# A change to a kernel

A Trainium2 kernel in raw Bass for eight cores. Each change is traced through the code before it is run; then its result is given, and at the end why.

## The inputs

From the reference program:

~~~python
kernel_name = 'mk_sandwich_d1_jaxref_1024_47e4a7'
def setup_inputs(seed: int = 0):
    np.random.seed(seed)
    _w = jnp.asarray
    def _L0_attn_setup():
        import jax, jax.numpy as jnp
        import numpy as np
        DIM = 1024
        HEADS = 16
        DIM_HEAD = 64
        B, S = (4, 2048)
        key = jax.random.key(seed)
        ks = jax.random.split(key, 6)
        sd = 1.0 / np.sqrt(DIM)
        return {'latents': jax.random.normal(ks[0], (B, S, DIM), dtype=jnp.float32), 'ln_gamma': jnp.ones((DIM,), dtype=jnp.float32), 'ln_beta': jnp.zeros((DIM,), dtype=jnp.float32), 'Wq': jax.random.normal(ks[1], (DIM, HEADS * DIM_HEAD), dtype=jnp.float32) * sd, 'Wk': jax.random.normal(ks[2], (DIM, HEADS * DIM_HEAD), dtype=jnp.float32) * sd, 'Wv': jax.random.normal(ks[3], (DIM, HEADS * DIM_HEAD), dtype=jnp.float32) * sd, 'Wo': jax.random.normal(ks[4], (HEADS * DIM_HEAD, DIM), dtype=jnp.float32) * sd}
    _L0_attn_in = _L0_attn_setup()
    def _L0_ffn_setup():
        import jax, jax.numpy as jnp
        import numpy as np
        DIM = 1024
        def _reference_tuple_inner(x, W_r, W_k, W_v, mu_r, mu_k):
            B, T, C = x.shape
            x_prev = jnp.concatenate([jnp.zeros((B, 1, C), x.dtype), x[:, :-1, :]], axis=1)
            xr = mu_r * x + (1.0 - mu_r) * x_prev
            xk = mu_k * x + (1.0 - mu_k) * x_prev
            r = jax.nn.sigmoid(jnp.einsum('btc,dc->btd', xr, W_r))
            k = jnp.einsum('btc,dc->btd', xk, W_k)
            k_act = jnp.square(jax.nn.relu(k))
            out = r * jnp.einsum('btc,dc->btd', k_act, W_v)
            new_state = x[:, -1, :]
            return (out, new_state)
        key = jax.random.key(seed)
        ks = jax.random.split(key, 6)
        B, T, C = (8, 2048, DIM)
        x = jax.random.normal(ks[0], (B, T, C), dtype=jnp.float32)
        s = 1.0 / np.sqrt(C)
        W_r = jax.random.uniform(ks[1], (C, C), jnp.float32, -s, s)
        W_k = jax.random.uniform(ks[2], (C, C), jnp.float32, -s, s)
        W_v = jax.random.uniform(ks[3], (C, C), jnp.float32, -s, s)
        mu_r = jax.random.uniform(ks[4], (C,), jnp.float32)
        mu_k = jax.random.uniform(ks[5], (C,), jnp.float32)
        return {'x': x, 'W_r': W_r, 'W_k': W_k, 'W_v': W_v, 'mu_r': mu_r, 'mu_k': mu_k}
    _L0_ffn_in = _L0_ffn_setup()
    _d = {
        "L0_attn_latents": _L0_attn_in["latents"],
        "L0_attn_ln_gamma": _L0_attn_in["ln_gamma"],
        "L0_attn_ln_beta": _L0_attn_in["ln_beta"],
        "L0_attn_Wq": _L0_attn_in["Wq"],
        "L0_attn_Wk": _L0_attn_in["Wk"],
        "L0_attn_Wv": _L0_attn_in["Wv"],
        "L0_attn_Wo": _L0_attn_in["Wo"],
        "L0_ffn_W_r": _L0_ffn_in["W_r"],
        "L0_ffn_W_k": _L0_ffn_in["W_k"],
        "L0_ffn_W_v": _L0_ffn_in["W_v"],
        "L0_ffn_mu_r": _L0_ffn_in["mu_r"],
        "L0_ffn_mu_k": _L0_ffn_in["mu_k"],
    }
    _x0 = _d["L0_attn_latents"]
    _d["L0_attn_latents"] = jax.random.normal(jax.random.fold_in(jax.random.key(seed), 1), (8, 4096, 1024), dtype=_x0.dtype)
    del _x0
    return _d
~~~

## The kernel

This version passes the check below. Parts that the changes do not touch are left out, as marked.

~~~python
import itertools
import numpy as np
from contextlib import ExitStack
import concourse.bass as bass
import concourse.mybir as mybir
from concourse.bass_utils import run_bass_kernel_spmd
F32 = mybir.dt.float32
BF16 = mybir.dt.bfloat16
AF = mybir.ActivationFunctionType
ALU = mybir.AluOpType
AX = mybir.AxisListType
EPS = 1e-5
def build_nc(S=4096, D=1024, H=16, dh=64):
    CT = D // 128
    NT = S // 128
    QC = S // 512
    KT = S // 128
    NP = H // 2
    EC = D // 512
    NPAIR = QC * NP
# ... lines 21 to 24 left out
    x_h = nc.dram_tensor("x", [S, D], F32, kind="ExternalInput").ap()
# ... lines 26 to 35 left out
    wb_h = {n: nc.dram_tensor(n + "_b", [D, D], BF16, kind="Internal").ap()
            for n in ("wo", "wrt", "wkt", "wvt")}
    x1_h = nc.dram_tensor("x1_h", [S, D], F32, kind="Internal").ap()
    with ExitStack() as top:
        E = top.enter_context
        def sem(name):
            return E(nc.semaphore(name))
        def sems(name, n):
            return [E(nc.semaphore(name + str(i))) for i in range(n)]
        d_const = sem("d_const")
        d_x = sems("d_x", 4)
        d_win = {n: sem("d_" + n) for n in ("wk", "wq", "wv")}
        d_wb = sem("d_wb")
        d_kqs = sems("d_kqs", NP)
# ... lines 50 to 55 stand in the diff
        d_out = sems("d_out", 2)
        s_ident = sem("s_ident")
        s_stat = sem("s_stat")
# ... lines 59 to 77 left out
        s_exp = sem("s_exp")
        s_av1 = sem("s_av1")
        s_av = sem("s_av")
        s_oev = sem("s_oev")
        s_bct = sem("s_bct")
        s_rec = sem("s_rec")
# ... lines 84 to 89 stand in the diff
        s_x1 = sem("s_x1")
        s_var2 = sem("s_var2")
        s_rs2 = sem("s_rs2")
        s_xn = sem("s_xn")
        s_mix = sem("s_mix")
        s_kact = sem("s_kact")
        s_var3 = sem("s_var3")
# ... lines 97 to 99 left out
        P = E(ExitStack()).enter_context
        ident_sb = P(nc.sbuf_tensor("ident_sb", [128, 128], BF16))
# ... lines 102 to 108 left out
        st_sb = [P(nc.sbuf_tensor(f"st{i}", [128, 12], F32)) for i in range(2)]
        mv_sb = [P(nc.sbuf_tensor(f"mv{i}", [128, 2], F32)) for i in range(2)]
        rs_sb = [P(nc.sbuf_tensor(f"rs{i}", [128, 1], F32)) for i in range(2)]
        mv1_sb = [P(nc.sbuf_tensor(f"mv1_{i}", [128, 2], F32)) for i in range(2)]
        rs1_sb = [P(nc.sbuf_tensor(f"rs1_{i}", [128, 1], F32)) for i in range(2)]
        mv2_sb = [P(nc.sbuf_tensor(f"mv2_{i}", [128, 2], F32)) for i in range(2)]
# ... lines 115 to 123 stand in the diff
        rec_sb = P(nc.sbuf_tensor("rec_sb", [32, 32], F32))
        bc_sb = P(nc.sbuf_tensor("bc_sb", [64, 1024], F32))
        at_sb = P(nc.sbuf_tensor("at_sb", [128, 2 * NP * 512], BF16))
        start = ExitStack()
        A = start.enter_context
# ... lines 129 to 132 left out
        betr_sb = A(nc.sbuf_tensor("betr_sb", [128, CT * 128], BF16))
        bqk_sb = A(nc.sbuf_tensor("bqk_sb", [128, 2 * NP], F32))
        bvb_sb = A(nc.sbuf_tensor("bvb_sb", [128, D], F32))
        w_sb = {n: A(nc.sbuf_tensor(n + "_sb", [128, CT * D], BF16)) for n in ("wk", "wq", "wv")}
        x_sb = A(nc.sbuf_tensor("x_sb", [128, 4 * D], F32))
        xa_sb = A(nc.sbuf_tensor("xa_sb", [128, 4 * D], BF16))
        xT_sb = A(nc.sbuf_tensor("xT_sb", [128, 2 * CT * 512], BF16))
# ... lines 140 to 147 left out
        ps_pj = A(nc.psum_tensor("ps_pj", [128, 2048], F32))
        ps_t = [A(nc.psum_tensor(f"ps_t{i}", [128, 1024], BF16)) for i in range(2)]
        ps_f = A(nc.psum_tensor("ps_f", [128, 512], F32))
        ps_n = A(nc.psum_tensor("ps_n", [128, 512], F32))
        start.close()
        wr_sb = P(nc.sbuf_tensor("wr_sb", [128, 2 * CT * D], BF16))
        xnT_sb = P(nc.sbuf_tensor("xnT_sb", [128, CT * 514], BF16))
        xrT_sb = P(nc.sbuf_tensor("xrT_sb", [128, CT * 512], BF16))
        xkT_sb = P(nc.sbuf_tensor("xkT_sb", [128, CT * 512], BF16))
        dm_sb = P(nc.sbuf_tensor("dm_sb", [128, 2 * 512], BF16))
        kact_sb = P(nc.sbuf_tensor("kact_sb", [128, CT * 512], BF16))
        k1_sb = P(nc.sbuf_tensor("k1_sb", [128, 2 * 512], BF16))
        rt_sb = P(nc.sbuf_tensor("rt_sb", [128, 4 * D], BF16))
        orow_sb = P(nc.sbuf_tensor("orow_sb", [128, 2 * D], F32))
        grow_sb = P(nc.sbuf_tensor("grow_sb", [128, 2 * D], F32))
# ... lines 163 to 168 stand in the diff
        alias.close()
        ps_bg = P(nc.psum_tensor("ps_bg", [128, 1024], F32))
        ps_o = P(nc.psum_tensor("ps_o", [128, 1024], F32))
        def landed(n, ring, size=16):
            return size * (n // ring + 1)
        def exp_n(idx, kt):
            return idx * KT + kt + 1
        UNITS = 3 * NP
        NUNIT = QC * UNITS
        TAIL = ([("o", j) for j in range(4)] + [("v", 0), ("v", 1)] + [("t", j) for j in range(4)]
                + [("v", 2), ("v", 3)] + [("r", j) for j in range(4)] + [("k", j) for j in range(4)])
        FIRST = dict(zip(TAIL, (12, 26, 40, 54, 68, 82, 97, 100, 103, 106, 108, 122, 136, 150, 164, 178,
                                192, 206, 220, 234)))
        WIDTH = 11
# ... lines 183 to 194 stand in the diff
            for (kind, j), first in FIRST.items():
                if kind == "t" and k == first:
                    found += [(kind, j, c) for c in range(CT)]
                elif kind != "t" and first <= k < first + WIDTH:
# ... lines 199 to 208 left out
        halves_at = {n: [] for n in range(KT + 3)}
        for j in range(KT):
            halves_at[first_half(j)].append((j, False))
# ... lines 212 to 217 stand in the diff
            for i in range(NT):
                if i >= 4:
                    e.wait_ge(s_xa, i - 3)
                e.dma_start(out=x_sb[:, i % 4 * D:(i % 4 + 1) * D],
                            in_=x_h[i * 128:(i + 1) * 128, :]).then_inc(d_x[i % 4], 16)
            def kv_load(idx):
                qc, pj, sl = idx // NP, idx % NP, idx % 2
                if idx >= 2:
                    e.wait_ge(s_av, idx - 1)
                e.dma_start(out=q_sb[:, sl * 512:(sl + 1) * 512],
                            in_=qt_h[pj * 128:(pj + 1) * 128, qc * 512:(qc + 1) * 512]).then_inc(d_kv[sl], 16)
                e.dma_start(out=kT_sb[:, sl * S:(sl + 1) * S],
                            in_=kt_h[pj * 128:(pj + 1) * 128, :]).then_inc(d_kv[sl], 16)
                e.dma_start(out=v_sb[:, sl * KT * VW:(sl + 1) * KT * VW], in_=v_h[pj]).then_inc(d_kv[sl], 16)
            def w_load(name, slot):
# ... lines 233 to 242 stand in the diff
                if t >= 2:
                    e.wait_ge(s_out, t - 1)
                e.dma_start(out=x1c_sb[:, t % 2 * D:(t % 2 + 1) * D],
                            in_=x1_h[t * 128:(t + 1) * 128, :]).then_inc(d_x1c[t % 2], 16)
            for o in range(NP):
                e.wait_ge(d_kqs[o], 16 * 2 * QC)
            for s in range(2):
                e.wait_ge(d_vs[s], 16 * (QC // 2))
            kv_load(0)
            for idx in range(NPAIR):
                qc, pj = idx // NP, idx % NP
                ch = qc - 1
# ... lines 255 to 270 left out
                if pj == 3 and ch >= 1:
                    x1c_load(4 * (ch - 1) + 2)
                    x1c_load(4 * (ch - 1) + 3)
                if pj == 5 and ch >= 0:
                    if ch >= 1:
                        bg_done(e, "v", ch - 1, 3)
                    w_load("wkt", 1)
                if pj == 7:
                    if ch >= 0:
                        bg_done(e, "r", ch, 3)
                    else:
# ... lines 282 to 307 stand in the diff
            e.memset(identf_sb[:], 1.0).then_inc(s_ident, 1)
            e.wait_ge(s_ident, 1)
            e.affine_select(ident_sb[:], identf_sb[:], [[-1, 128]], ALU.is_equal, 0.0, base=0,
# ... lines 311 to 317 left out
            def rstd(t, mv, rs, scale, eps, ready, done):
# ... lines 319 to 321 left out
                e.tensor_tensor(rs[t % 2][:], rs[t % 2][:], mhalf_sb[:], ALU.pow).then_inc(done, 1)
# ... lines 323 to 329 left out
            for n in range(QC):
                for u in range(UNITS):
# ... lines 332 to 343 left out
                    e.tensor_tensor(sq_sb[:, o * 512:(o + 1) * 512], kq_sb[:, o * 512:(o + 1) * 512],
                                    kq_sb[:, o * 512:(o + 1) * 512], ALU.mult).then_inc(s_sq, 1)
            e.wait_ge(s_prod, 1)
            e.tensor_tensor(root_sb[:], prod_sb[:], phalf_sb[:], ALU.pow).then_inc(s_root, 1)
# ... lines 348 to 358 stand in the diff
                rstd(t, mv2_sb, rs2_sb, 1.0, EPS, s_var2, s_rs2)
            def rstd3(t):
                rstd(t, mv3_sb, rs3_sb, 1.0, 4 * EPS, s_var3, s_rs3)
            for qc in range(1, QC):
                ch = qc - 1
                for k in range(NK):
                    if due("o", k, 1) is not None:
                        rstd1(4 * ch + due("o", k, 1))
                    if due("o", k, 5) is not None:
                        rstd2(4 * ch + due("o", k, 5))
                        x1_store(4 * ch + due("o", k, 5))
# ... lines 370 to 386 stand in the diff
            e.memset(mhalf_sb[:], -0.5)
            e.memset(phalf_sb[:], 0.5)
            e.memset(ps_n[:], 0.0)
            e.memset(stage_sb[64:96, :], 1.0)
# ... lines 391 to 405 stand in the diff
                    e.wait_ge(s_tr, t - 3)
                o = t % 4 * D
                e.tensor_scalar(xa_sb[:, o:o + D], x_sb[:, o:o + D], mv_sb[t % 2][:, 0:1], rs_sb[t % 2][:],
                                ALU.subtract, ALU.mult).then_inc(s_xa, 1)
            def take_tile(t):
                e.wait_ge(s_tr, t + 1)
                xo = t // 4 % 2 * CT * 512
                e.tensor_copy(xT_sb[:, xo:xo + CT * 512].rearrange("p (c s) -> p c s", s=512)
# ... lines 414 to 432 left out
            for n in range(QC):
                for u in range(UNITS):
                    unit, o = n * UNITS + u, u % NP
                    bank = ps_pj[:, unit % 4 * 512:(unit % 4 + 1) * 512]
# ... lines 437 to 441 left out
                    if n == 0 and u == 2 * NP:
                        for ec in range(EC):
                            e.wait_ge(s_fold_mm, 3 + ec)
                            e.tensor_copy(bvb_sb[:, ec * 512:(ec + 1) * 512], ps_f[:]).then_inc(s_fold, 1)
# ... lines 446 to 455 left out
                    else:
                        it, ec = o // EC, o % EC
                        if o == 0 and n >= 2:
                            e.wait_ge(d_vs[n % 2], landed(n - 2, 2))
                        vo = n % 2 * NP * 4 * VW
                        e.tensor_tensor(
# ... lines 462 to 465 left out
                            ALU.add).then_inc(s_pjv, 1)
# ... lines 467 to 486 left out
            for half in range(2):
                e.tensor_scalar(spread_sb[:, half * 4:(half + 1) * 4], ident_sb[:, 0:128:32],
                                root_sb[:, half:half + 1], -0.125, ALU.mult, ALU.mult).then_inc(s_spread, 1)
            e.wait_ge(s_bias_mm, 1)
            e.tensor_copy(bias_sb[:], ps_f[:, 0:NP]).then_inc(s_bias, 1)
            def pair_out(idx):
                if idx >= 1:
                    e.wait_ge(s_at, idx)
                e.wait_ge(s_av, idx + 1)
                e.tensor_copy(stage_sb[0:65, :], ps_o[0:65, :]).then_inc(s_oev, 1)
# ... lines 497 to 506 left out
            def pair_back(half):
                e.transpose(bc_sb[half * 32:(half + 1) * 32, :], turn_sb[:])
            def pair_norm(idx, r2):
                ao = (idx // NP % 2 * NP + idx % NP) * 512
                if r2 == 0:
                    e.drain()
                mult = e.tensor_tensor(at_sb[r2 * 64:(r2 + 1) * 64, ao:ao + 512], stage_sb[0:64, r2 * 512:(r2 + 1) * 512],
# ... lines 514 to 541 stand in the diff
                cols = xnT_sb[:].rearrange("p (c s) -> p c s", s=514)
                if ch == 0:
                    e.memset(cols[:, :, 1:2], 0.0)
                else:
                    e.tensor_copy(cols[:, :, 1:2], cols[:, :, 513:514])
                e.drain()
            def mix(c):
# ... lines 549 to 551 left out
                e.tensor_sub(dm, xnT_sb[:, a:a + 512], xnT_sb[:, b:b + 512])
                e.drain()
                e.scalar_tensor_tensor(xrT_sb[:, c * 512:(c + 1) * 512], dm, mur_sb[:, c:c + 1],
                                       xnT_sb[:, b:b + 512], ALU.mult, ALU.add)
# ... lines 556 to 568 stand in the diff
                e.tensor_copy(orow_sb[:, t % 2 * D:(t % 2 + 1) * D], ps_bg[:]).then_inc(s_bgfree, 1)
            def take_t(t):
                bg_done(e, "t", t // 4, t % 4)
                g = t % 4
                e.tensor_copy(xnT_sb[:].rearrange("p (c s) -> p c s", s=514)[:, :, 2 + g * 128:2 + (g + 1) * 128],
                              ps_tb[:].rearrange("p (c s) -> p c s", s=128)).then_inc(s_bgfree, 1)
            def take_k(ch, j):
                bg_done(e, "k", ch, j)
                if ch or j:
                    e.wait_ge(s_kact, 4 * ch + j)
                e.tensor_scalar_max(k1_sb[:], ps_bg[:], 0.0).then_inc(s_bgfree, 1)
            def square_k(j):
                e.drain()
                e.tensor_mul(kact_sb[:, j * 1024:(j + 1) * 1024], k1_sb[:], k1_sb[:]).then_inc(s_kact, 1)
            def take_v(t):
# ... lines 584 to 591 stand in the diff
                    take_o(t0 + due("o", k, 1))
                if ch >= 1 and due("v", k, 1) is not None:
                    take_v(t1 + due("v", k, 1))
                if due("k", k, 1) is not None:
                    take_k(ch, due("k", k, 1))
                if k == FIRST["t", 0]:
                    seam(ch)
                if due("t", k, 1) is not None:
                    take_t(t0 + due("t", k, 1))
# ... lines 601 to 632 left out
            pair_out(NPAIR - 1)
            pair_turn()
            pair_wide()
            pair_back(0)
# ... lines 637 to 669 stand in the diff
                    unit, o = n * UNITS + u, u % NP
                    if u < 2 * NP:
                        e.wait_ge(s_pjv, unit + 1)
# ... lines 673 to 680 left out
            def tanh(t):
                ch, j = t // 4, t % 4
                bg_done(e, "r", ch, j)
                if j == 0 and ch >= 1:
                    bg_done(e, "v", ch - 1, 3)
                    e.wait_ge(s_var3, 4 * ch)
                e.activation(rt_sb[:, j * D:(j + 1) * D], ps_bg[:], AF.Tanh, scale=0.5).then_inc(s_bgfree, 1)
            for qc in range(QC):
                for k in range(NK):
                    kt, idx = k % KT, qc * NP + k // KT
                    e.wait_ge(s_sct, exp_n(idx, kt))
                    if idx == 0 and kt == 0:
                        e.wait_ge(s_bias, 1)
                    bp, eo = kt % 2 * 1024, (idx * KT + kt) % RING * 1024
                    e.activation(exp_sb[:, eo:eo + 1024], ps_sc[:, bp:bp + 1024], AF.Exp,
# ... lines 696 to 703 stand in the diff
                if t >= 2:
                    e.wait_ge(s_trv, t - 1)
                for c in range(CT):
                    xo = t % 4 * D + c * 128
                    mm = e.transpose(ps_t[t % 2][:, c * 128:(c + 1) * 128], xa_sb[:, xo:xo + 128], ident_sb[:])
                mm.then_inc(s_tr, 1)
# ... lines 710 to 722 left out
            for n in range(QC):
                xo = n % 2 * CT * 512
                for u in range(UNITS):
                    unit, o = n * UNITS + u, u % NP
                    name = ("wk", "wq", "wv")[u // NP]
                    if n == 0 and u in (0, NP):
                        e.wait_ge(d_win[name], 16 * CT)
                        for j in range(NP):
                            for c in range(CT):
                                mm = e.matmul(ps_f[:, u + j:u + j + 1],
                                              w_sb[name][:, c * D + j * 128:c * D + (j + 1) * 128],
                                              betb_sb[:, c:c + 1], start=(c == 0), stop=(c == CT - 1))
                        mm.then_inc(s_fold_mm, 1)
                        e.wait_ge(s_fold, (u // NP + 1) * CT)
                    if n == 0 and u == 2 * NP:
                        e.wait_ge(d_win[name], 16 * CT)
                        for ec in range(EC):
                            if ec:
                                e.wait_ge(s_fold, 2 * CT + ec)
                            for c in range(CT):
                                mm = e.matmul(ps_f[:], betr_sb[:, c * 128:(c + 1) * 128],
                                              w_sb[name][:, c * D + ec * 512:c * D + (ec + 1) * 512],
                                              start=(c == 0), stop=(c == CT - 1))
                            mm.then_inc(s_fold_mm, 1)
                        e.wait_ge(s_fold, 3 * CT + EC)
# ... lines 748 to 755 left out
                    bank = ps_pj[:, unit % 4 * 512:(unit % 4 + 1) * 512]
                    for c in range(CT):
                        if u < 2 * NP:
                            mm = e.matmul(bank, w_sb[name][:, c * D + o * 128:c * D + (o + 1) * 128],
                                          xT_sb[:, xo + c * 512:xo + (c + 1) * 512],
                                          start=(c == 0), stop=(c == CT - 1))
                        else:
                            it, ec = o // EC, o % EC
                            mm = e.matmul(bank, xT_sb[:, xo + c * 512 + it * 128:xo + c * 512 + (it + 1) * 128],
                                          w_sb[name][:, c * D + ec * 512:c * D + (ec + 1) * 512],
                                          start=(c == 0), stop=(c == CT - 1))
                    mm.then_inc(s_pj, 1)
            e.wait_ge(s_spread, 2)
            e.matmul(ps_f[:, 0:NP], onesf_sb[:], spread_sb[:], start=True, stop=True).then_inc(s_bias_mm, 1)
            def av_half(idx, kt, second):
                n = idx * KT + kt
                if not second:
                    e.wait_ge(s_exp, exp_n(idx, kt))
                    if kt == 0 and idx >= 1:
                        e.wait_ge(s_oev, idx)
# ... lines 776 to 778 left out
                for half in range(2):
# ... lines 780 to 783 left out
                    mm = e.matmul(ps_o[0:65, r2 * 512:(r2 + 1) * 512], v_sb[lo:lo + 64, vo:vo + 65],
                                  exp_sb[lo:lo + 64, eo:eo + 512], start=(kt == 0 and not second),
                                  stop=(kt == KT - 1 and second))
                if not second:
                    mm.then_inc(s_av1, 1)
                elif kt == KT - 1:
                    mm.then_inc(s_av, 1)
            def row_wait(kind, ch, j):
                n = number[kind, ch, j]
                if n >= 1:
                    e.wait_ge(s_bgfree, n)
                if kind == "o" and j == 0:
                    e.wait_ge(s_at, NP * (ch + 1))
                    e.wait_ge(d_w[0], 16 * (2 * ch + 1))
                if kind == "r" and j == 0:
                    e.wait_ge(s_mix, CT * (ch + 1))
                    e.wait_ge(d_w[0], 16 * (2 * ch + 2))
                if kind == "k" and j == 0:
                    e.wait_ge(d_w[1], 16 * (2 * ch + 1))
                if kind == "v" and j == 0:
                    e.wait_ge(s_kact, 4 * (ch + 1))
                    if ch < QC - 1:
                        e.wait_ge(d_w[1], 16 * (2 * ch + 2))
                    else:
                        e.wait_ge(d_w[0], 16 * (2 * ch + 3))
                if kind == "t":
                    e.wait_ge(s_xn, 4 * ch + j + 1)
            def row_slot(kind, ch, j, i):
                if i == 0:
                    row_wait(kind, ch, j)
                if kind == "t":
                    mm = e.transpose(ps_tb[:, i * 128:(i + 1) * 128], xn_sb[:, j * D + i * 128:j * D + (i + 1) * 128],
                                     ident_sb[:])
                    if i == CT - 1:
                        mm.then_inc(s_bgmm, 1)
                    return
                if i == CT:
                    e.wait_ge(s_bghalf, halves[kind, ch, j] + 1)
                c = i % CT
                slot = 1 if kind == "k" or (kind == "v" and ch < QC - 1) else 0
                wo = (slot * CT + c) * D
                for half in range(2):
                    lo, bank = half * 64, half if i < CT else 1 - half
                    if kind == "o":
                        ao = (ch % 2 * NP + c) * 512 + j * 128
                        rows = at_sb[lo:lo + 64, ao:ao + 128]
                    elif kind == "r":
                        rows = xrT_sb[lo:lo + 64, c * 512 + j * 128:c * 512 + (j + 1) * 128]
                    else:
                        rows = kact_sb[lo:lo + 64, c * 512 + j * 128:c * 512 + (j + 1) * 128]
                    out = ps_bg[:, bank * 512:(bank + 1) * 512]
                    if kind == "k":
                        w = wr_sb[lo:lo + 64, wo + (2 * j + bank) * 128:wo + (2 * j + bank + 1) * 128]
                        mm = e.matmul(out, w, xkT_sb[lo:lo + 64, c * 512:(c + 1) * 512],
                                      start=(i == 0), stop=(i == 2 * CT - 1))
                    else:
                        mm = e.matmul(out, rows, wr_sb[lo:lo + 64, wo + bank * 512:wo + (bank + 1) * 512],
                                      start=(i == 0), stop=(i == 2 * CT - 1))
                if i == CT - 1:
                    mm.then_inc(s_bghalf, 1)
                if i == 2 * CT - 1:
                    mm.then_inc(s_bgmm, 1)
            e.wait_ge(s_bias, 1)
            for qc in range(QC):
                for k in range(NK):
# ... lines 849 to 851 left out
                    if n >= 2:
                        e.wait_ge(s_exp, n - 1)
                    if kt == 0:
                        e.wait_ge(d_kv[sl], landed(idx, 2, 48))
                    bp = kt % 2 * 1024
                    for r2 in range(2):
                        lo = r2 * 64
                        mm = e.matmul(ps_sc[:, bp + r2 * 512:bp + (r2 + 1) * 512],
                                      kT_sb[lo:lo + 64, sl * S + kt * 128:sl * S + (kt + 1) * 128],
                                      q_sb[lo:lo + 64, sl * 512:(sl + 1) * 512], start=True, stop=True)
                    mm.then_inc(s_sct, 1)
                    slots = slots_at(k) if qc >= 1 else []
                    slots = [(kind, chunk_of(qc, kind), j, i) for kind, j, i in slots if chunk_of(qc, kind) >= 0]
                    ready = [(idx - 1, j, second) for j, second in halves_at.get(kt + KT, []) if idx >= 1]
                    ready += [(idx, j, second) for j, second in halves_at[kt]]
                    for half in ready[:2]:
                        av_half(*half)
                    for slot in slots:
                        row_slot(*slot)
                    for half in ready[2:]:
                        av_half(*half)
# ... lines 873 to 884 stand in the diff
        block.scalar(scalar_prog)
        block.tensor(tensor_prog)
    return nc
def _prep_inputs(L0_attn_latents, L0_attn_ln_gamma, L0_attn_ln_beta, L0_attn_Wq,
                 L0_attn_Wk, L0_attn_Wv, L0_attn_Wo, L0_ffn_W_r, L0_ffn_W_k,
                 L0_ffn_W_v, L0_ffn_mu_r, L0_ffn_mu_k):
    D = np.asarray(L0_attn_Wq).shape[0]
    CT = D // 128
# ... lines 893 to 904 left out
def kernel(**inputs):
    x, com = _prep_inputs(**inputs)
    B, S, D = x.shape
# ... lines 908 to 911 left out
~~~

## The check

Each version is built for the chip and then run in the instruction-level simulator with its race detector on. The run must end, and the outputs must be finite and agree with the reference within bounds. A version can fail by a data race, a semaphore race, a deadlock, NaN or inf, wrong values, a read of memory that it has not written, or a refusal by the build. The simulator fills memory that was never written with NaN and refuses most reads of bytes that still belong to an earlier tile.

## Change 1, to the kernel above

~~~diff
--- before.py
+++ after.py
@@ -50,6 +50,7 @@
         d_vs = sems("d_vs", 2)
         d_kv = sems("d_kv", 2)
         d_w = sems("d_w", 2)
+        d_w3 = sem("d_w3")
         d_xr = sems("d_xr", 3)
         d_x1s = sems("d_x1s", 3)
         d_x1c = sems("d_x1c", 2)
@@ -84,6 +85,12 @@
         s_at = sem("s_at")
         s_bgmm = sem("s_bgmm")
         s_bghalf = sem("s_bghalf")
+        s_end = sem("s_end")
+        s_endfree = sems("s_endfree", 4)
+        s_orow = sem("s_orow")
+        s_seam = sem("s_seam")
+        s_xnT = sem("s_xnT")
+        s_relu = sem("s_relu")
         s_bgfree = sem("s_bgfree")
         s_var1 = sem("s_var1")
         s_rs1 = sem("s_rs1")
@@ -115,9 +122,19 @@
         rs2_sb = [P(nc.sbuf_tensor(f"rs2_{i}", [128, 1], F32)) for i in range(2)]
         mv3_sb = [P(nc.sbuf_tensor(f"mv3_{i}", [128, 2], F32)) for i in range(2)]
         rs3_sb = [P(nc.sbuf_tensor(f"rs3_{i}", [128, 1], F32)) for i in range(2)]
+        alias = ExitStack()
+        e4_sb = alias.enter_context(nc.sbuf_tensor("e4_sb", [128, 4 * D], F32))
+        alias.close()
         kT_sb = P(nc.sbuf_tensor("kT_sb", [128, 2 * S], BF16))
+        alias = ExitStack()
+        w3_sb = alias.enter_context(nc.sbuf_tensor("w3_sb", [128, CT * D], BF16))
+        alias.close()
         v_sb = P(nc.sbuf_tensor("v_sb", [128, 2 * KT * VW], BF16))
         q_sb = P(nc.sbuf_tensor("q_sb", [128, 2 * 512], BF16))
+        alias = ExitStack()
+        gx_sb = alias.enter_context(nc.sbuf_tensor("gx_sb", [128, 2 * D], F32))
+        x1e_sb = alias.enter_context(nc.sbuf_tensor("x1e_sb", [128, D], F32))
+        alias.close()
         exp_sb = P(nc.sbuf_tensor("exp_sb", [128, RING * 1024], BF16))
         stage_sb = P(nc.sbuf_tensor("stage_sb", [128, 1024], F32))
         turn_sb = P(nc.sbuf_tensor("turn_sb", [32, 1024], F32))
@@ -163,6 +180,9 @@
         x1_sb = P(nc.sbuf_tensor("x1_sb", [128, 3 * D], F32))
         x1c_sb = P(nc.sbuf_tensor("x1c_sb", [128, 2 * D], F32))
         xn_sb = P(nc.sbuf_tensor("xn_sb", [128, 4 * D], BF16))
+        alias = ExitStack()
+        ps_te = alias.enter_context(nc.psum_tensor("ps_te", [128, 8192], BF16))
+        alias.close()
         ps_sc = P(nc.psum_tensor("ps_sc", [128, 2048], F32))
         alias = ExitStack()
         ps_tb = alias.enter_context(nc.psum_tensor("ps_tb", [128, 1024], BF16))
@@ -183,12 +203,10 @@
         def chunk_of(qc, kind):
             return qc - 2 if kind == "v" else qc - 1
         number = {}
-        for qc in range(1, QC + 1):
+        for qc in range(1, QC):
             for kind, j in TAIL:
                 if chunk_of(qc, kind) >= 0:
                     number[kind, chunk_of(qc, kind), j] = len(number)
-        for j in range(4):
-            number["v", QC - 1, j] = len(number)
         halves = {b: i for i, b in enumerate(b for b in number if b[0] != "t")}
         def slots_at(k):
             found = []
@@ -212,6 +230,25 @@
             halves_at[first_half(j + 1) if j + 1 < KT else KT + 2].append((j, True))
         for n in halves_at:
             halves_at[n].sort()
+        C = QC - 1
+        END = ([("o", C, j) for j in range(4)] + [("v", C - 1, j) for j in range(4)] + [("t", C, j) for j in range(4)]
+               + [("r", C, j) for j in range(4)] + [("k", C, j) for j in range(4)] + [("v", C, j) for j in range(4)])
+        ended = {b: i for i, b in enumerate(END)}
+        def end_banks(n):
+            return (ps_bg[:], ps_sc[:, 0:1024], ps_sc[:, 1024:2048], ps_o[:])[n % 4]
+        def end_turned(n):
+            bank = (4, 0, 2, 6)[n % 4]
+            return ps_te[:, bank * 1024:(bank + 1) * 1024]
+        def x1_at(t):
+            return x1e_sb[:] if t == NT - 1 else x1_sb[:, t % 3 * D:(t % 3 + 1) * D]
+        def gated_at(t):
+            if t >= 4 * C:
+                return e4_sb[:, t % 4 * D:(t % 4 + 1) * D]
+            if t >= 4 * C - 2:
+                return gx_sb[:, t % 2 * D:(t % 2 + 1) * D]
+            return grow_sb[:, t % 2 * D:(t % 2 + 1) * D]
+        def end_done(e, kind, ch, j):
+            e.wait_ge(s_end, ended[kind, ch, j] + 1)
         def bg_done(e, kind, ch, j):
             e.wait_ge(s_bgmm, number[kind, ch, j] + 1)
         def sync_prog(e):
@@ -233,10 +270,12 @@
                 e.dma_start(out=wr_sb[:, slot * CT * D:(slot + 1) * CT * D].rearrange("p (c d) -> p c d", d=D),
                             in_=wb_h[name].rearrange("(c p) d -> p c d", p=128)).then_inc(d_w[slot], 16)
             def x_load(t):
-                if t >= 3:
+                if t == NT - 1:
+                    e.wait_ge(s_av, NPAIR)
+                elif t >= 3:
                     e.wait_ge(d_x1s[t % 3], landed(t - 3, 3))
                     e.wait_ge(s_xn, t - 2)
-                e.dma_start(out=x1_sb[:, t % 3 * D:(t % 3 + 1) * D],
+                e.dma_start(out=x1_at(t),
                             in_=x_h[t * 128:(t + 1) * 128, :]).then_inc(d_xr[t % 3], 16)
             def x1c_load(t):
                 e.wait_ge(d_x1s[t % 3], landed(t, 3))
@@ -282,26 +321,22 @@
                         e.wait_ge(s_bias, 1)
                         e.wait_ge(d_wb, 4 * CT * 16)
                     w_load("wo", 0)
-            ch = QC - 1
-            bg_done(e, "k", ch - 1, 3)
+            for it in range(3):
+                x_load(4 * C + it)
+            bg_done(e, "k", C - 1, 3)
             w_load("wvt", 1)
-            for it in range(3):
-                x_load(4 * ch + it)
-            x1c_load(4 * (ch - 1))
-            x1c_load(4 * (ch - 1) + 1)
-            x_load(4 * ch + 3)
-            bg_done(e, "o", ch, 3)
+            e.wait_ge(s_av, NPAIR)
+            e.dma_start(out=w3_sb[:].rearrange("p (c d) -> p c d", d=D),
+                        in_=wb_h["wkt"].rearrange("(c p) d -> p c d", p=128)).then_inc(d_w3, 16)
+            x_load(4 * C + 3)
+            x1c_load(4 * (C - 1))
+            x1c_load(4 * (C - 1) + 1)
+            end_done(e, "o", C, 3)
             w_load("wrt", 0)
-            x1c_load(4 * (ch - 1) + 2)
-            x1c_load(4 * (ch - 1) + 3)
-            bg_done(e, "v", ch - 1, 3)
-            w_load("wkt", 1)
-            x1c_load(4 * ch)
-            x1c_load(4 * ch + 1)
-            bg_done(e, "r", ch, 3)
-            w_load("wvt", 0)
-            x1c_load(4 * ch + 2)
-            x1c_load(4 * ch + 3)
+            x1c_load(4 * (C - 1) + 2)
+            x1c_load(4 * (C - 1) + 3)
+            for it in range(4):
+                x1c_load(4 * C + it)
             for s in range(2):
                 e.wait_ge(d_out[s], 16 * (NT // 2))
         def gpsimd_prog(e):
@@ -348,11 +383,11 @@
             def x1_store(t):
                 e.wait_ge(s_x1, t + 1)
                 e.dma_start(out=x1_h[t * 128:(t + 1) * 128, :],
-                            in_=x1_sb[:, t % 3 * D:(t % 3 + 1) * D]).then_inc(d_x1s[t % 3], 16)
+                            in_=x1_at(t)).then_inc(d_x1s[t % 3], 16)
             def out_store(t):
                 e.wait_ge(s_out, t + 1)
                 e.dma_start(out=out_h[t * 128:(t + 1) * 128, :],
-                            in_=grow_sb[:, t % 2 * D:(t % 2 + 1) * D]).then_inc(d_out[t % 2], 16)
+                            in_=gated_at(t)).then_inc(d_out[t % 2], 16)
             def rstd1(t):
                 rstd(t, mv1_sb, rs1_sb, 1.0, EPS, s_var1, s_rs1)
             def rstd2(t):
@@ -370,17 +405,32 @@
                     if ch >= 1 and due("v", k, 2) is not None:
                         rstd3(4 * (ch - 1) + due("v", k, 2))
                         out_store(4 * (ch - 1) + due("v", k, 2))
-            ch = QC - 1
-            for j in range(4):
-                rstd1(4 * ch + j)
-                rstd2(4 * ch + j)
-                x1_store(4 * ch + j)
-            for j in range(4):
-                rstd3(4 * (ch - 1) + j)
-                out_store(4 * (ch - 1) + j)
-            for j in range(4):
-                rstd3(4 * ch + j)
-                out_store(4 * ch + j)
+            a, b = 4 * (C - 1), 4 * C
+            rstd1(b)
+            rstd1(b + 1)
+            rstd2(b)
+            x1_store(b)
+            rstd1(b + 2)
+            rstd2(b + 1)
+            x1_store(b + 1)
+            rstd1(b + 3)
+            rstd2(b + 2)
+            x1_store(b + 2)
+            rstd2(b + 3)
+            x1_store(b + 3)
+            for t in (a, a + 2):
+                rstd3(t)
+                rstd3(t + 1)
+                out_store(t)
+                out_store(t + 1)
+            rstd3(b)
+            rstd3(b + 1)
+            out_store(b)
+            rstd3(b + 2)
+            out_store(b + 1)
+            rstd3(b + 3)
+            out_store(b + 2)
+            out_store(b + 3)
         def vector_prog(e):
             e.memset(onesb_sb[:], 1.0)
             e.memset(onesf_sb[:], 1.0)
@@ -391,15 +441,15 @@
             e.memset(vst_sb[:], 1.0).then_inc(s_vones, 1)
             e.drain()
             turn = itertools.count()
-            def stats(src, off, mv, done):
+            def stats(src, mv, done):
                 st = st_sb[next(turn) % 2]
                 for half in range(EC):
-                    e.bn_stats(st[:, half * 6:half * 6 + 6], src[:, off + half * 512:off + (half + 1) * 512])
+                    e.bn_stats(st[:, half * 6:half * 6 + 6], src[:, half * 512:(half + 1) * 512])
                 e.drain()
                 e.bn_aggr(mv[:], st[:, 0:6 * EC]).then_inc(done, 1)
             def x_stats(t):
                 e.wait_ge(d_x[t % 4], landed(t, 4))
-                stats(x_sb, t % 4 * D, mv_sb[t % 2], s_stat)
+                stats(x_sb[:, t % 4 * D:(t % 4 + 1) * D], mv_sb[t % 2], s_stat)
             def x_apply(t):
                 e.wait_ge(s_rstd, t + 1)
                 if t >= 4:
@@ -514,28 +564,29 @@
                                        bc_sb[:, r2 * 512:(r2 + 1) * 512], ALU.mult)
                 if r2 == 1:
                     mult.then_inc(s_at, 1)
+            def orow_at(t):
+                if t >= 4 * C:
+                    return e4_sb[:, t % 4 * D:(t % 4 + 1) * D]
+                return orow_sb[:, t % 2 * D:(t % 2 + 1) * D]
             def residual1(t):
-                oo, xo = t % 2 * D, t % 3 * D
                 e.wait_ge(s_rs1, t + 1)
-                e.tensor_scalar(orow_sb[:, oo:oo + D], orow_sb[:, oo:oo + D], mv1_sb[t % 2][:, 0:1],
+                e.tensor_scalar(orow_at(t), orow_at(t), mv1_sb[t % 2][:, 0:1],
                                 rs1_sb[t % 2][:], ALU.subtract, ALU.mult)
                 e.drain()
                 e.wait_ge(d_xr[t % 3], landed(t, 3))
-                e.tensor_tensor(x1_sb[:, xo:xo + D], x1_sb[:, xo:xo + D], orow_sb[:, oo:oo + D],
-                                ALU.add).then_inc(s_x1, 1)
+                e.tensor_tensor(x1_at(t), x1_at(t), orow_at(t), ALU.add).then_inc(s_x1, 1)
             def stats1(t):
                 e.drain()
-                stats(orow_sb, t % 2 * D, mv1_sb[t % 2], s_var1)
+                stats(orow_at(t), mv1_sb[t % 2], s_var1)
             def stats2(t):
                 e.drain()
-                stats(x1_sb, t % 3 * D, mv2_sb[t % 2], s_var2)
+                stats(x1_at(t), mv2_sb[t % 2], s_var2)
             def stats3(t):
                 e.drain()
-                stats(grow_sb, t % 2 * D, mv3_sb[t % 2], s_var3)
+                stats(gated_at(t), mv3_sb[t % 2], s_var3)
             def norm2(t):
-                xo = t % 3 * D
                 e.wait_ge(s_rs2, t + 1)
-                e.tensor_scalar(xn_sb[:, t % 4 * D:(t % 4 + 1) * D], x1_sb[:, xo:xo + D], mv2_sb[t % 2][:, 0:1],
+                e.tensor_scalar(xn_sb[:, t % 4 * D:(t % 4 + 1) * D], x1_at(t), mv2_sb[t % 2][:, 0:1],
                                 rs2_sb[t % 2][:], ALU.subtract, ALU.mult).then_inc(s_xn, 1)
             def seam(ch):
                 e.drain()
@@ -556,13 +607,12 @@
                 e.scalar_tensor_tensor(xkT_sb[:, c * 512:(c + 1) * 512], dm, muk_sb[:, c:c + 1],
                                        xnT_sb[:, b:b + 512], ALU.mult, ALU.add).then_inc(s_mix, 1)
             def final(t):
-                go = t % 2 * D
                 e.wait_ge(s_rs3, t + 1)
-                e.tensor_scalar(grow_sb[:, go:go + D], grow_sb[:, go:go + D], mv3_sb[t % 2][:, 0:1],
+                e.tensor_scalar(gated_at(t), gated_at(t), mv3_sb[t % 2][:, 0:1],
                                 rs3_sb[t % 2][:], ALU.subtract, ALU.mult)
                 e.drain()
                 e.wait_ge(d_x1c[t % 2], landed(t, 2))
-                e.tensor_tensor(grow_sb[:, go:go + D], grow_sb[:, go:go + D], x1c_sb[:, go:go + D],
+                e.tensor_tensor(gated_at(t), gated_at(t), x1c_sb[:, t % 2 * D:(t % 2 + 1) * D],
                                 ALU.add).then_inc(s_out, 1)
             def take_o(t):
                 bg_done(e, "o", t // 4, t % 4)
@@ -584,8 +634,15 @@
                 bg_done(e, "v", t // 4, t % 4)
                 if t >= 2:
                     e.wait_ge(d_out[t % 2], landed(t - 2, 2))
-                e.scalar_tensor_tensor(grow_sb[:, t % 2 * D:(t % 2 + 1) * D], rt_sb[:, t % 4 * D:(t % 4 + 1) * D],
+                e.scalar_tensor_tensor(gated_at(t), rt_sb[:, t % 4 * D:(t % 4 + 1) * D],
                                        1.0, ps_bg[:], ALU.add, ALU.mult).then_inc(s_bgfree, 1)
+            def take_end_v(t):
+                n = ended["v", t // 4, t % 4]
+                end_done(e, "v", t // 4, t % 4)
+                if t < 4 * C - 2:
+                    e.wait_ge(d_out[t % 2], landed(t - 2, 2))
+                e.scalar_tensor_tensor(gated_at(t), rt_sb[:, t % 4 * D:(t % 4 + 1) * D], 1.0, end_banks(n),
+                                       ALU.add, ALU.mult).then_inc(s_endfree[n % 4], 1)
             def row_step(ch, k):
                 t0, t1 = 4 * ch, 4 * (ch - 1)
                 if due("o", k, 1) is not None:
@@ -637,33 +694,62 @@
             pair_back(1)
             pair_norm(NPAIR - 1, 0)
             pair_norm(NPAIR - 1, 1)
-            ch = QC - 1
-            for t in range(4 * ch, 4 * ch + 4):
-                take_o(t)
+            a, b = 4 * (C - 1), 4 * C
+            seam(C)
+            e.engine_nop().then_inc(s_seam, 1)
+            def stats1_end(t):
+                e.wait_ge(s_orow, t % 4 + 1)
                 stats1(t)
-                residual1(t)
-                stats2(t)
-                norm2(t)
-            for t in range(4 * (ch - 1), 4 * (ch - 1) + 2):
-                take_v(t)
-                stats3(t)
-                final(t)
-            seam(ch)
-            for t in range(4 * ch, 4 * ch + 4):
-                take_t(t)
+            stats1_end(b)
+            stats1_end(b + 1)
+            residual1(b)
+            residual1(b + 1)
+            stats2(b)
+            stats1_end(b + 2)
+            stats2(b + 1)
+            norm2(b)
+            stats1_end(b + 3)
+            residual1(b + 2)
+            norm2(b + 1)
+            residual1(b + 3)
+            stats2(b + 2)
+            take_end_v(a)
+            stats2(b + 3)
+            norm2(b + 2)
+            take_end_v(a + 1)
+            norm2(b + 3)
+            take_end_v(a + 2)
+            take_end_v(a + 3)
+            e.wait_ge(s_xnT, 4)
             for c in range(CT):
                 mix(c)
-            for t in range(4 * (ch - 1) + 2, 4 * ch):
-                take_v(t)
-                stats3(t)
-                final(t)
-            for j in range(4):
-                take_k(ch, j)
-                square_k(j)
-            for t in range(4 * ch, 4 * ch + 4):
-                take_v(t)
-                stats3(t)
-                final(t)
+            def square_end(j):
+                e.wait_ge(s_relu, j + 1)
+                e.tensor_mul(kact_sb[:, j * 1024:(j + 1) * 1024], k1_sb[:], k1_sb[:]).then_inc(s_kact, 1)
+            stats3(a)
+            stats3(a + 1)
+            final(a)
+            final(a + 1)
+            square_end(0)
+            stats3(a + 2)
+            square_end(1)
+            stats3(a + 3)
+            final(a + 2)
+            square_end(2)
+            final(a + 3)
+            square_end(3)
+            take_end_v(b)
+            stats3(b)
+            take_end_v(b + 1)
+            stats3(b + 1)
+            final(b)
+            take_end_v(b + 2)
+            stats3(b + 2)
+            final(b + 1)
+            take_end_v(b + 3)
+            stats3(b + 3)
+            final(b + 2)
+            final(b + 3)
         def scalar_prog(e):
             for n in range(QC):
                 for u in range(UNITS):
@@ -696,8 +782,27 @@
                                  bias=bias_sb[:, k // KT:k // KT + 1], scale=0.125).then_inc(s_exp, 1)
                     if qc >= 1 and due("r", k, 0) is not None:
                         tanh(4 * (qc - 1) + due("r", k, 0))
-            for t in range(4 * (QC - 1), 4 * QC):
-                tanh(t)
+            for j in range(4):
+                n = ended["o", C, j]
+                end_done(e, "o", C, j)
+                e.activation(e4_sb[:, j * D:(j + 1) * D], end_banks(n), AF.Copy).then_inc(s_orow, 1)
+            e.wait_ge(s_seam, 1)
+            for j in range(4):
+                n = ended["t", C, j]
+                end_done(e, "t", C, j)
+                e.activation(xnT_sb[:].rearrange("p (c s) -> p c s", s=514)[:, :, 2 + j * 128:2 + (j + 1) * 128],
+                             end_turned(n).rearrange("p (c s) -> p c s", s=128), AF.Copy).then_inc(s_xnT, 1)
+            e.wait_ge(s_endfree[3], 1)
+            for j in range(4):
+                n = ended["r", C, j]
+                end_done(e, "r", C, j)
+                e.activation(rt_sb[:, j * D:(j + 1) * D], end_banks(n), AF.Tanh,
+                             scale=0.5).then_inc(s_endfree[n % 4], 1)
+            for j in range(4):
+                n = ended["k", C, j]
+                end_done(e, "k", C, j)
+                e.wait_ge(s_kact, 4 * C + j)
+                e.activation(k1_sb[:], end_banks(n), AF.Relu).then_inc(s_relu, 1)
         def tensor_prog(e):
             def give_tile(t):
                 e.wait_ge(s_xa, t + 1)
@@ -873,12 +978,82 @@
             for n in (KT, KT + 1, KT + 2):
                 for j, second in halves_at[n]:
                     av_half(NPAIR - 1, j, second)
-            for kind, j in TAIL:
-                for i in range(CT if kind == "t" else 2 * CT):
-                    row_slot(kind, chunk_of(QC, kind), j, i)
+            def end_wait(n):
+                kind = END[n][0]
+                if n == 0:
+                    e.wait_ge(s_bgfree, len(number))
+                elif n < 3:
+                    e.wait_ge(s_exp, NPAIR * KT - 2 + n)
+                elif n == 3:
+                    e.wait_ge(s_oev, NPAIR)
+                elif END[n - 4][0] == "o":
+                    e.wait_ge(s_orow, n - 3)
+                elif END[n - 4][0] == "t":
+                    e.wait_ge(s_xnT, n % 4 + 1)
+                elif END[n - 4][0] == "k":
+                    e.wait_ge(s_relu, n % 4 + 1)
+                else:
+                    e.wait_ge(s_endfree[n % 4], {"v": 1, "r": 2}[END[n - 4][0]])
+            def end_mm(kind, ch, j, c):
+                n = ended[kind, ch, j]
+                banks = end_banks(n)
+                for ec in range(EC):
+                    if kind == "o":
+                        ao = (ch % 2 * NP + c) * 512 + j * 128
+                        left, right = at_sb[:, ao:ao + 128], wr_sb[:, c * D + ec * 512:c * D + (ec + 1) * 512]
+                    elif kind == "r":
+                        left = xrT_sb[:, c * 512 + j * 128:c * 512 + (j + 1) * 128]
+                        right = wr_sb[:, c * D + ec * 512:c * D + (ec + 1) * 512]
+                    elif kind == "k":
+                        left = w3_sb[:, c * D + (2 * j + ec) * 128:c * D + (2 * j + ec + 1) * 128]
+                        right = xkT_sb[:, c * 512:(c + 1) * 512]
+                    else:
+                        left = kact_sb[:, c * 512 + j * 128:c * 512 + (j + 1) * 128]
+                        right = wr_sb[:, (CT + c) * D + ec * 512:(CT + c) * D + (ec + 1) * 512]
+                    mm = e.matmul(banks[:, ec * 512:(ec + 1) * 512], left, right, start=(c == 0), stop=(c == CT - 1))
+                if c == CT - 1:
+                    mm.then_inc(s_end, 1)
+            e.wait_ge(s_at, NPAIR - 1)
+            e.wait_ge(d_w[0], 16 * (2 * C + 1))
             for j in range(4):
-                for i in range(2 * CT):
-                    row_slot("v", QC - 1, j, i)
+                end_wait(j)
+                for c in range(CT - 1):
+                    end_mm("o", C, j, c)
+            e.wait_ge(s_at, NPAIR)
+            for j in range(4):
+                end_mm("o", C, j, CT - 1)
+            e.wait_ge(s_kact, 4 * C)
+            e.wait_ge(d_w[1], 16 * (2 * (C - 1) + 2))
+            for j in range(4):
+                end_wait(4 + j)
+                for c in range(CT):
+                    end_mm("v", C - 1, j, c)
+            for j in range(4):
+                n = 8 + j
+                end_wait(n)
+                e.wait_ge(s_xn, 4 * C + j + 1)
+                for c in range(CT):
+                    mm = e.transpose(end_turned(n)[:, c * 128:(c + 1) * 128],
+                                     xn_sb[:, j * D + c * 128:j * D + (c + 1) * 128], ident_sb[:])
+                mm.then_inc(s_end, 1)
+            e.wait_ge(d_w[0], 16 * (2 * C + 2))
+            for j in range(4):
+                end_wait(12 + j)
+            for c in range(CT):
+                e.wait_ge(s_mix, CT * C + c + 1)
+                for j in range(4):
+                    end_mm("r", C, j, c)
+            e.wait_ge(d_w3, 16)
+            for j in range(4):
+                end_wait(16 + j)
+                for c in range(CT):
+                    end_mm("k", C, j, c)
+            for c in range(CT):
+                e.wait_ge(s_kact, 4 * C + c // 2 + 1)
+                for j in range(4):
+                    if c == 0:
+                        end_wait(20 + j)
+                    end_mm("v", C, j, c)
         block.sync(sync_prog)
         block.gpsimd(gpsimd_prog)
         block.vector(vector_prog)
~~~

### Trace

1. The hunks in order.
   - New semaphores: `d_w3`, `s_end`, `s_endfree[4]`, `s_orow`, `s_seam`, `s_xnT`, `s_relu`.
   - SBUF aliases: `e4_sb` on `kT_sb`, `w3_sb` on `v_sb`, `gx_sb` and `x1e_sb` on `exp_sb`. `ps_te` lies over all of PSUM.
   - `number` loses the last round; `END`/`ended`, `end_banks`, `x1_at` and `gated_at` appear.
   - Sync: `x_load(31)` gets a new wait and buffer; the tail loads are reordered.
   - GpSimd: tail rstd and stores are reordered.
   - Vector: `stats` takes a view; the tail is rewritten, with `take_end_v`, `square_end` and an early `seam`.
   - Scalar: Copy, Tanh and Relu evacuate PSUM.
   - Tensor: `end_mm` uses full rows over four bank pairs.

2. Sizes: QC=8, NT=32, NP=8, NPAIR=64, C=7. `e4_sb` is 4·1024·4 = 16384 B and `kT_sb` is 2·4096·2 = 16384 B, an exact fit. `w3_sb` is 16384 B over `v_sb` at 128·VW B; an overhang would fall in `q_sb`, which is idle by then. `gx_sb`+`x1e_sb` is 12288 B over RING·2048 B; RING is on a left-out line, so nothing is concluded from it.

3. Does PSUM agree? `ps_sc` holds banks 0-3, `ps_bg` 4-5, `ps_o` 6-7. `end_banks` is (bg, sc low, sc high, o) and `end_turned` picks 4, 0, 2, 6, in 1024 bf16 = 2 KiB units. They match. Each `ec` half is its own bank with `start=(c == 0)`, so four tiles open at once do not clear each other's bits.

4. Can the tensor engine overwrite a bank still being read? n=0 waits `s_bgfree` ≥ 16+6·20 = 136, every earlier group. n=1 waits `s_exp` ≥ 2047, which is `exp_n(63,30)`, the last reader of the low half; n=2 waits 2048; n=3 waits `s_oev` ≥ 64. Then n=4..7 wait `s_orow` 1..4, n=8..11 wait `s_endfree` ≥ 1, n=12..15 wait `s_xnT` 1..4, n=16..19 wait `s_endfree` ≥ 2, and n=20..23 wait `s_relu` 1..4. Each names the reader of n-4. Closed.

5. `s_endfree[i]` is raised by two engines. Vector's first comes from `take_end_v(24+i)`; Scalar's Tanh follows `e.wait_ge(s_endfree[3], 1)`, which follows all four Vector ones in queue order. Vector's third needs the later matmuls. The increments are in one order. That same wait also keeps `rt_sb` from being overwritten too early.

6. Aliased bytes. `e4_sb` is first written by Scalar after `end_done(e, "o", C, j)`; the tensor engine's reads of `kT_sb` precede it, and the Trainium skill's TensorE page states that matmuls complete in program order. `w3_sb` and `x1e_sb` are loaded after `e.wait_ge(s_av, NPAIR)`, so all reads of V and of the exponentials are over. `gx_sb` is written behind `s_end`. These close.

7. Handshakes in the tail. Relu j waits `s_kact` ≥ 28+j, and `square_end(j)` waits `s_relu` ≥ j+1: `k1_sb` alternates properly. `seam(C)` ends in a drain, then raises `s_seam`, which Scalar awaits before writing `xnT_sb`; `mix` waits `s_xnT` ≥ 4. The layer-norm rings: `stats1(30)` comes after `residual1(28)`, `stats2(30)` after `norm2(28)`, `stats3(30)` after `final(28)`. GpSimd runs rstd1(28), rstd1(29), rstd2(28), store(28), rstd1(30), and Vector supplies each in that order. No cycle is seen.

8. Weights. `d_w[1]` is awaited at 224, the fourteenth load, the only one outstanding. `wrt` is loaded after the last output projection and awaited at 256. `d_w3` is awaited at 16. They close. `d_out`: `take_end_v(24)` waits for 22 and 25 for 23; tiles 26 and up have fresh buffers, and the last waits ask for the full total. Fine.

9. Next, `x_load`. Before the change every load with t ≥ 3 waited `d_x1s[t % 3]` and `s_xn` ≥ t-2. For t=31 those gave: the store of 28 landed, 28 normalised. Now t=31 has only `e.wait_ge(s_av, NPAIR)`, while still raising `d_xr[31 % 3]` = `d_xr[1]`. Load 28 also raises `d_xr[1]`. Is load 28 known to have landed when load 31 is issued?

10. Values: loads 1, 4, ..., 25 bring `d_xr[1]` to 144; load 28 carries it to 160, load 31 to 176. The waiter is `residual1(28)`: `e.wait_ge(d_xr[t % 3], landed(t, 3))` = 16·(9+1) = 160. Sync issues loads 28, 29, 30, waits for "k" of chunk 6, issues `wvt`, waits `s_av`, issues `w3`, then load 31. Nothing there waits for `d_xr[1]`. `s_av` = 64 comes from the attention matmuls, which do not read `x1_sb`. `residual1(28)` runs after `pair_norm(63, 1)`, hence after `s_av` is already 64.

11. So loads 28 and 31 can be in flight on one semaphore while Vector waits for 160. The Trainium skill's DMA page says a completion is up to sixteen separate increments, that completion is not first in, first out per issuing engine, and that two transfers in flight sharing a semaphore can satisfy the wait of the earlier one. Issue from the same queue does not close it. Load 28 is usually early in time, but no edge says so.

12. The same loss on `d_x1s[1]`. `x1_store(28)` takes it to 160 and `x1_store(31)` to 176. Formerly load 31 waited `landed(28,3)` = 160 before tile 31 could be formed. Now GpSimd issues store 31 on `s_x1` ≥ 32, with no wait for store 28, and `x1c_load(28)` waits 160 only after `s_out` ≥ 27, later than that. Both stores can count toward this wait, so `x1_h` rows of tile 28 could be read early as well.

13. Tiles 29 and 30 use slots 2 and 0 and meet no later transfer, so only slot 1 is affected.

14. Weighing: banks, aliases and handshakes close. Moving tile 31 into its own buffer removed a data hazard but also dropped the waits that kept `d_xr[1]` and `d_x1s[1]` to one transfer in flight. The missing order holds on every schedule, and the wait at 160 in `residual1(28)` is met first. The values would probably still be right in a run, so the forecast is a semaphore race from the detector.

Verdict before the run: it fails with a semaphore race (chance of passing: 14 in 100).

### Result

The version failed with a semaphore race.

~~~text
SemaphoreRace: DVE (I-5123) waits for semaphore $125 d_xr1 >= 160, which can be met by SP (I-576) (incremented it to 160) and also by SP (I-588) (incremented it to 176): on hardware the wait may pass after either.
~~~

## Trying a fix

Steps 9 to 12 found this: I-576 is the load of tile 28, I-588 that of tile 31, and I-5123 the wait in `residual1(28)`. Load 31 must follow 160 on `d_xr[1]`; store 31 must likewise follow 160 on `d_x1s[1]`.

~~~diff
--- before.py
+++ after.py
@@ -273,4 +273,5 @@
                 if t == NT - 1:
                     e.wait_ge(s_av, NPAIR)
+                    e.wait_ge(d_xr[t % 3], landed(t - 3, 3))
                 elif t >= 3:
                     e.wait_ge(d_x1s[t % 3], landed(t - 3, 3))
@@ -383,4 +384,6 @@
             def x1_store(t):
                 e.wait_ge(s_x1, t + 1)
+                if t == NT - 1:
+                    e.wait_ge(d_x1s[t % 3], landed(t - 3, 3))
                 e.dma_start(out=x1_h[t * 128:(t + 1) * 128, :],
                             in_=x1_at(t)).then_inc(d_x1s[t % 3], 16)
~~~

Increments of load 31 and store 31 now come after the sixteen that each earlier wait at 160 counts, so neither can stand in for them. Both new waits name transfers already issued on the same queue, so no cycle arises, and tile 31 keeps its own buffer. `d_out` and `d_x1c` recount cleanly. The remaining risk is a fault hidden by the first, such as the overlay of `gx_sb` and `x1e_sb`, whose fit rests on the left-out `RING`. Chance of passing: 82 in 100.

The patched version passed the check.

The run confirms that the patched version passes, though it was not run on a chip. The patch cures the fault and keeps tile 31's own buffer; load 31 no longer overlaps load 28, nor store 31 store 28. The wait in `x1_store` was not tested alone. "Load 31 must follow 160" holds only while both loads count on `d_xr[1]`; a semaphore of its own would also do, and likewise for the store.

## Why change 1 failed

The deciding rule is in the Trainium skill's DMA page: two DMAs in flight may not share a semaphore while a wait on it asks for the first one's count alone. The first kernel was protected because load 31 waited for `d_x1s[1]` ≥ 160 and `s_xn` ≥ 29, both of which follow the use of load 28. By that page a chip is exposed as well: the add could read part of tile 28 before it lands. That harm was not run.

The trace in hindsight. The trace's forecast was right. Steps 10 and 11 decided it.

Step 12 is false in "`x1c_load(28)` waits 160 only after `s_out` ≥ 27". Its wait on `d_x1s[1]` comes before its own `s_out` wait; what precedes it is `s_out` ≥ 26, from `x1c_load(27)`. The finding survives, since Vector reaches `residual1(31)` before `final(25)`.

The message does not reach that second fault. The patched version closes it in the code: store 31 waits for `d_x1s[1]` ≥ 160, so its increments come after those that `x1c_load(28)` counts.

Step 2's overhang that "would fall in `q_sb`" rests on the unprinted VW: `q_sb` holds 2048 B per partition, so `v_sb` and `q_sb` together hold `w3_sb` only with VW of at least 112. Step 7's "Vector supplies each in that order" is not exact: `residual1(28)`, which `x1_store(28)` awaits, comes before `stats2(28)`, which `rstd2(28)` awaits. An early supply makes no cycle, so its conclusion stands.

To carry over. When a transfer moves out of a ring into its own buffer and drops the ring's waits, check whether it still increments the ring's semaphore while an earlier transfer on it may be in flight, and whether some wait asks for the earlier transfer's count alone.
